# A change to a kernel

A Trainium2 kernel in raw Bass. Each change is traced through the code before it is run; then its result is given, and at the end why.

## The inputs

From the reference program:

~~~python
kernel_name = 'mk_adj_seq_d1_adj_r2_2232e3'
_drawn_inputs = setup_inputs
def setup_inputs(seed: int=0):
    np.random.seed(seed)
    _w = jnp.asarray
    def _rec_inputs():
        import jax
        import jax.numpy as jnp
        _gk = jax.random.key(seed)
        x = -0.0005207 + 1.001 * jax.random.normal(jax.random.fold_in(_gk, 1), (64, 128, 256), jnp.float32)
        _a = jax.random.bernoulli(jax.random.fold_in(_gk, 2), 0.0625, (64, 128, 128))
        _a = jnp.logical_or(_a, jnp.swapaxes(_a, -1, -2))
        _a = jnp.logical_or(_a, jnp.eye(128, dtype=bool))
        adj = _a.astype(jnp.int32)
        return (x, adj)
    x, adj = _rec_inputs()
    def _L0_gnn_setup():
        import jax, jax.numpy as jnp
        import numpy as np
        B, S, D, H = (2, 1024, 256, 8)
        HD = D // H
        EPS = 1e-05
        def _ln(x, g, b):
            mu = jnp.mean(x, axis=-1, keepdims=True)
            var = jnp.mean((x - mu) ** 2, axis=-1, keepdims=True)
            return (x - mu) * jax.lax.rsqrt(var + EPS) * g + b
        key = jax.random.key(seed)
        ks = jax.random.split(key, 16)
        x = jax.random.normal(ks[0], (B, S, D), dtype=jnp.float32)
        adj = jax.random.randint(ks[1], (B, S, S), 0, 2, dtype=jnp.int32)
        adj = adj.at[:, jnp.arange(S), jnp.arange(S)].set(1)
        edge_attr = jax.random.normal(ks[2], (B, S, S), dtype=jnp.float32)
        sc = 1.0 / np.sqrt(D)
        p = lambda k, shp: jax.random.normal(k, shp, dtype=jnp.float32) * sc
        return {'x': x, 'adj_matrix': adj, 'edge_attr_matrix': edge_attr, 'ln1_g': jnp.ones((D,)), 'ln1_b': jnp.zeros((D,)), 'ln2_g': jnp.ones((D,)), 'ln2_b': jnp.zeros((D,)), 'wq': p(ks[3], (D, D)), 'bq': jnp.zeros((D,)), 'wk': p(ks[4], (D, D)), 'bk': jnp.zeros((D,)), 'wv': p(ks[5], (D, D)), 'bv': jnp.zeros((D,)), 'wo': p(ks[6], (D, D)), 'bo': jnp.zeros((D,)), 'w1': p(ks[7], (D, 4 * D)), 'b1': jnp.zeros((4 * D,)), 'w2': p(ks[8], (4 * D, D)), 'b2': jnp.zeros((D,))}
    _L0_gnn_all = _L0_gnn_setup()
    _L0_gnn_in = {k: v for k, v in _L0_gnn_all.items() if k in ('ln1_g', 'ln1_b', 'ln2_g', 'ln2_b', 'wq', 'bq', 'wk', 'bk', 'wv', 'bv', 'wo', 'bo', 'w1', 'b1', 'w2', 'b2')}
    del _L0_gnn_all
    return {'x': x, 'adj': adj, 'L0_gnn_ln1_g': _L0_gnn_in['ln1_g'], 'L0_gnn_ln1_b': _L0_gnn_in['ln1_b'], 'L0_gnn_ln2_g': _L0_gnn_in['ln2_g'], 'L0_gnn_ln2_b': _L0_gnn_in['ln2_b'], 'L0_gnn_wq': _L0_gnn_in['wq'], 'L0_gnn_bq': _L0_gnn_in['bq'], 'L0_gnn_wk': _L0_gnn_in['wk'], 'L0_gnn_bk': _L0_gnn_in['bk'], 'L0_gnn_wv': _L0_gnn_in['wv'], 'L0_gnn_bv': _L0_gnn_in['bv'], 'L0_gnn_wo': _L0_gnn_in['wo'], 'L0_gnn_bo': _L0_gnn_in['bo'], 'L0_gnn_w1': _L0_gnn_in['w1'], 'L0_gnn_b1': _L0_gnn_in['b1'], 'L0_gnn_w2': _L0_gnn_in['w2'], 'L0_gnn_b2': _L0_gnn_in['b2']}
def setup_inputs(seed=0):
    import zlib
    import numpy as np
    out = dict(_drawn_inputs(seed))
    spreads = {'L0_gnn_ln1_g': (1.0, 0.2),
     'L0_gnn_ln1_b': (0.0, 0.1),
     'L0_gnn_ln2_g': (1.0, 0.2),
     'L0_gnn_ln2_b': (0.0, 0.1),
     'L0_gnn_bq': (0.0, 0.267),
     'L0_gnn_bk': (0.0, 0.8),
     'L0_gnn_bv': (0.0, 0.1),
     'L0_gnn_bo': (0.0, 0.1),
     'L0_gnn_b1': (0.0, 0.1),
     'L0_gnn_b2': (0.0, 0.1)}
    factors = {}
    for name, (base, spread) in spreads.items():
        noise = np.random.default_rng([zlib.crc32(name.encode()), seed]).standard_normal(out[name].shape)
        drawn = base * np.exp(spread * noise) if base else spread * noise
        out[name] = jnp.asarray(drawn.astype(out[name].dtype))
    for name, factor in factors.items():
        out[name] = (out[name] * factor).astype(out[name].dtype)
    return out
~~~

## The kernel

This version passes the check below. Parts that the changes do not touch are left out, as marked.

~~~python
from contextlib import ExitStack
import concourse.bass as bass
from concourse import mybir
ALU = mybir.AluOpType
ACT = mybir.ActivationFunctionType
F32 = mybir.dt.float32
F32R = mybir.dt.float32r
I32 = mybir.dt.int32
P = 128
D = 256
DC = D // P
NH = 8
HD = D // NH
HC = P // HD
FF = 4 * D
# ... lines 16 to 21 stand in the diff
UNIT = 8
def gnn_layer(nc, x, adj, ln1_g, ln1_b, ln2_g, ln2_b, wq, bq, wk, bk, wv, bv, wo, bo, w1, b1, w2, b2, out):
    NG = x.shape[0] // GG
    xs = x.rearrange("b s d -> (b s) d")
    adjs = adj.rearrange("b s t -> (b s) t")
    outs = out.rearrange("b s d -> (b s) d")
    ROWS = T // UNIT
    with ExitStack() as ctx:
        def sb(name, shape, dt=F32):
            return ctx.enter_context(nc.sbuf_tensor(name, shape, dt))
        def sem(name):
            return ctx.enter_context(nc.semaphore(name))
# ... lines 34 to 39 left out
        bias_col = sb("bias_col", [P, 3 * DC + FC])
        bq_scaled = sb("bq_scaled", [P, DC])
        bo_row = sb("bo_row", [P, D])
        b2_row = sb("b2_row", [P, D])
        ident = sb("ident", [P, P])
# ... lines 45 to 52 left out
        mv1 = sb("mv1", [P, GG, 2])
        ve1 = sb("ve1", [P, GG])
        rs1 = sb("rs1", [P, GG])
        nx = sb("nx", [P, GG, D])
        nxT_hi = sb("nxT_hi", [P, DC, T], F32R)
        nxT_lo = sb("nxT_lo", [P, DC, T], F32R)
        qT = sb("qT", [P, DC, T])
        kT = sb("kT", [P, DC, T])
        v = sb("v", [P, GG, D])
# ... lines 62 to 68 stand in the diff
        probT = sb("probT", [P, NH, P])
        rT = sb("rT", [P, DC, P])
        oT = sb("oT", [P, DC, P])
        oT_hi = sb("oT_hi", [P, DC, P], F32R)
        oT_lo = sb("oT_lo", [P, DC, P], F32R)
        x1 = sb("x1", [P, GG, D])
        st2 = sb("st2", [P, GG, 6])
        mv2 = sb("mv2", [P, GG, 2])
# ... lines 77 to 94 stand in the diff
        s_bcol, d_bcol, s_bo, d_bo = sem("s_bcol"), sem("d_bcol"), sem("s_bo"), sem("d_bo")
        d_st1, d_mv1, p_ve1, p_rs1, d_nx = sem("d_st1"), sem("d_mv1"), sem("p_ve1"), sem("p_rs1"), sem("d_nx")
        s_nxT, a_nxT, d_nxT = sem("s_nxT"), sem("a_nxT"), sem("d_nxT")
        s_qk, a_qk, s_v, d_v = sem("s_qk"), sem("a_qk"), sem("s_v"), sem("d_v")
        d_adj, d_bias, p_xbo = sem("d_adj"), sem("d_bias"), sem("p_xbo")
        s_score, d_score, a_prob = sem("s_score"), sem("d_score"), sem("a_prob")
        s_probT, a_probT, d_probT = sem("s_probT"), sem("a_probT"), sem("d_probT")
        d_rinv, d_rwide, s_rT, a_rT = sem("d_rinv"), sem("d_rwide"), sem("s_rT"), sem("a_rT")
        s_oT, d_oT, a_oThi, d_oTlo = sem("s_oT"), sem("d_oT"), sem("a_oThi"), sem("d_oTlo")
        s_proj, d_x1, d_st2, d_mv2 = sem("s_proj"), sem("d_x1"), sem("d_st2"), sem("d_mv2")
        p_ve2, p_rs2, d_n2, p_x1b2 = sem("p_ve2"), sem("p_rs2"), sem("d_n2"), sem("p_x1b2")
        s_n2T, a_n2T, d_n2T = sem("s_n2T"), sem("a_n2T"), sem("d_n2T")
        s_up, a_h, d_hhi, d_hlo, s_down, d_y = (sem("s_up"), sem("a_h"), sem("d_hhi"), sem("d_hlo"),
                                                sem("s_down"), sem("d_y"))
        PER = UNIT // GG
        HALF = UNIT // DC
        def wait(eng, semaphore, value):
            if not isinstance(value, int) or value > 0:
                eng.wait_ge(semaphore, value)
        def split_product(psum, w, n_from, n_to, a_hi, a_lo, k, first, last, skip=False):
            for t, (l, r) in enumerate(((lo[w], a_hi), (hi[w], a_lo), (hi[w], a_hi))):
                mm = nc.tensor.matmul(psum, l[:, k, n_from:n_to], r, start=first and t == 0, stop=last and t == 2)
            return mm
        def split_product_rows(psum, a_hi, a_lo, w, k, first, last, skip=False):
            for t, (l, r) in enumerate(((a_hi, lo[w]), (a_lo, hi[w]), (a_hi, hi[w]))):
                mm = nc.tensor.matmul(psum, l, r[:, k, :], start=first and t == 0, stop=last and t == 2,
# ... lines 121 to 133 stand in the diff
                sp.dma_start(x_in[:, :, :], xs[bass.ds(g * ROWS, T), :].rearrange("(j p) d -> p j d", p=P)).then_inc(dma_x, 16)
            def load_adj(g):
                sp.dma_start(adj_in[:, :, :], adjs[bass.ds(g * ROWS, T), :].rearrange("(j p) d -> p j d", p=P)).then_inc(dma_adj, 16)
            load_x(0)
            with nc.allow_non_contiguous_dma(reason="vectors onto partitions, once"):
                for n, vec in enumerate((ln1_g, ln1_b, ln2_g, ln2_b)):
                    sp.dma_start(ln_cols[:, n, :], vec.rearrange("(k p) -> p k", p=P)).then_inc(dma_small, 16)
                for n, vec in enumerate((bq, bk, bv, b1)):
                    k = vec.shape[0] // P
                    sp.dma_start(bias_in[:, DC * n:DC * n + k], vec.rearrange("(k p) -> p k", p=P)).then_inc(dma_small, 16)
            for dst, vec in ((bo_row, bo), (b2_row, b2)):
                sp.dma_start(dst[:, :], vec.rearrange("(a d) -> a d", a=1).to_broadcast([P, D])).then_inc(dma_small, 16)
            for n, w in (("wq", wq), ("wk", wk), ("wv", wv)):
                sp.dma_start(raw[n][:, :, :], w.rearrange("(k p) n -> p k n", p=P)).then_inc(dma_qkv, 16)
# ... lines 148 to 175 stand in the diff
        def _(pool):
            pool.memset(ident[:, :], 0.0).then_inc(p_const, 1)
            pool.memset(eps_t[:, :], EPS).then_inc(p_const, 1)
            pool.memset(mhalf[:, :], -0.5).then_inc(p_const, 1)
            pool.wait_ge(p_const, 3)
            pool.affine_select(out=ident[:, :], in_=ident[:, :], compare_op=ALU.not_equal, fill=1.0, base=0,
                               pattern=[[-1, P]], channel_multiplier=1).then_inc(p_ident, 1)
            def rstd(mv, ve, rs, js, d_mv, p_ve, p_rs, at, inc):
                j0, j1 = js
                pool.wait_ge(d_mv, at)
                pool.tensor_tensor(ve[:, j0:j1], mv[:, j0:j1, 1], eps_t[:, j0:j1], ALU.add).then_inc(p_ve, inc)
                pool.wait_ge(p_ve, at)
# ... lines 188 to 213 stand in the diff
            pe.wait_ge(dma_small, 160)
            pe.wait_ge(dma_qkv, 48)
            pe.wait_ge(dma_rest, 48)
            col = 0
            for n, ln_b, chunks in (("wq", 1, DC), ("wk", 1, DC), ("wv", 1, DC), ("w1", 3, FC)):
                for m in range(chunks):
                    for k in range(DC):
                        mm = nc.tensor.matmul(att[:, 0, col:col + 1], raw[n][:, k, m * P:(m + 1) * P],
                                              ln_cols[:, ln_b, k:k + 1], start=(k == 0), stop=(k == DC - 1))
                    col += 1
            mm.then_inc(s_bcol, 1)
            pe.wait_ge(d_bcol, 1)
            for k in range(DC):
                mm = nc.tensor.matmul(att[:, 1, 0:D], bias_col[:, 2 * DC + k:2 * DC + k + 1].to_broadcast([P, P]),
# ... lines 228 to 236 stand in the diff
                    mm = nc.tensor.transpose(step[:, k, j * P:(j + 1) * P], nx[:, j, k * P:(k + 1) * P], ident[:, :])
                mm.then_inc(s_nxT, HALF)
            def project_qk(ga, m):
                if m == 0:
# ... lines 241 to 285 stand in the diff
                    p0 = (hh % HC) * HD
                    mm = nc.tensor.matmul(att[p0:p0 + HD, 3, (hh // HC) * P:(hh // HC + 1) * P],
                                          v[:, j, hh * HD:(hh + 1) * HD], probT[:, hh, :], start=True, stop=True,
                                          tile_position=(0, p0))
                mm.then_inc(s_oT, PER)
            def project_out(g, j):
                pe.wait_ge(a_rT, g + PER * (j + 1))
                pe.wait_ge(d_oTlo, g + PER * (j + 1))
                for k in range(DC):
# ... lines 295 to 365 stand in the diff
            act.wait_ge(dma_small, 160)
            act.wait_ge(dma_qkv, 48)
            for n in ("wq", "wk", "wv"):
                for k in range(DC):
                    w = act.activation(hi[n][:, k, :], raw[n][:, k, :], ACT.Identity, scale=ln_cols[:, 0, k:k + 1])
# ... lines 371 to 373 left out
            for k in range(DC):
                w = act.activation(hi["w1"][:, k, :], raw["w1"][:, k, :], ACT.Identity, scale=ln_cols[:, 2, k:k + 1])
            w.then_inc(a_whi, 1)
            act.copy(hi["w2"][:, :, :], raw["w2"][:, :, :]).then_inc(a_whi, 1)
            def nxT_high(ga, k):
                act.wait_ge(s_nxT, ga + HALF * (k + 1))
# ... lines 380 to 390 stand in the diff
                act.copy(n2T_hi[:, k, :], step[:, k, :]).then_inc(a_n2T, HALF)
            def gelu(gc, c):
                act.wait_ge(s_up, gc + c + 1)
                if c >= 2:
                    act.wait_ge(d_hlo, gc + c - 1)
                act.activation(h[:, c % 2, :], step[:, c % 2, :], ACT.Gelu,
                               bias=bias_col[:, 3 * DC + c:3 * DC + c + 1]).then_inc(a_h, 1)
            def softmax(g, j):
# ... lines 399 to 410 stand in the diff
                act.wait_ge(d_oT, g + PER * (j + 1))
                act.copy(oT_hi[:, :, :], oT[:, :, :]).then_inc(a_oThi, PER)
            act.wait_ge(d_bcol, 2)
            for k in range(DC):
# ... lines 415 to 450 stand in the diff
            def low(out_, full, high):
                return dve.tensor_tensor(out_, full, high.bitcast(F32), ALU.subtract)
            def ln_stats(src, st, mv, js, d_st, d_mv, at, inc):
# ... lines 454 to 456 left out
                dve.wait_ge(d_st, at)
# ... lines 458 to 461 left out
            def ln1_stats(ga):
                dve.wait_ge(dma_x, 2 * ga + 16)
                ln_stats(x_in, st1, mv1, range(GG), d_st1, d_mv1, ga + UNIT, UNIT)
            def ln1_apply(ga):
                dve.wait_ge(p_rs1, ga + UNIT)
                for j in range(GG):
                    i = dve.tensor_scalar(nx[:, j, :], x_in[:, j, :], mv1[:, j, 0:1], rs1[:, j:j + 1],
                                          ALU.subtract, ALU.mult)
                i.then_inc(d_nx, UNIT)
# ... lines 471 to 479 stand in the diff
                dve.scalar_tensor_tensor(out=adj_e[:, :, :], in0=adj_in[:, :, :], scalar=0.1, in1=adj_in[:, :, :],
                                         op0=ALU.mult, op1=ALU.mult).then_inc(d_adj, HALF)
                dve.wait_ge(d_adj, ga + UNIT)
                dve.scalar_tensor_tensor(out=edge_bias[:, :, :], in0=adj_m[:, :, :], scalar=MASKED, in1=adj_e[:, :, :],
                                         op0=ALU.mult, op1=ALU.add).then_inc(d_bias, UNIT)
            def score_max(g, j):
# ... lines 486 to 495 left out
            def sums_inverse(g, j):
                dve.wait_ge(a_prob, g + PER * (j + 1))
                dve.reciprocal(rinv[:, :], lsum[:, :]).then_inc(d_rinv, PER)
                dve.wait_ge(d_rinv, g + PER * (j + 1))
                dve.tensor_copy(r_wide[:, :].rearrange("p (h d) -> p h d", h=NH),
                                rinv[:, :].unsqueeze(2).to_broadcast([P, NH, HD])).then_inc(d_rwide, PER)
            def probT_out(g, j):
                dve.wait_ge(s_probT, g + PER * (j + 1))
                dve.tensor_copy(probT[:, 4:8, :], att[:, 1, :].rearrange("p (h q) -> p h q", h=4)).then_inc(d_probT, PER)
            def normalise(g, j):
                dve.wait_ge(s_oT, g + PER * (j + 1))
                dve.wait_ge(a_rT, g + PER * (j + 1))
                dve.tensor_tensor(oT[:, :, :], att[:, 3, 0:D].rearrange("p (c q) -> p c q", c=DC), rT[:, :, :],
                                  ALU.mult).then_inc(d_oT, PER)
                dve.wait_ge(a_oThi, g + PER * (j + 1))
                low(oT_lo[:, :, :], oT[:, :, :], oT_hi[:, :, :]).then_inc(d_oTlo, PER)
            def residual(g, j):
                dve.wait_ge(p_xbo, g + PER * (j + 1))
                wait(dve, p_x1b2, g - UNIT + PER * (j + 1))
                dve.wait_ge(s_proj, g + PER * (j + 1))
                dve.tensor_tensor(x1[:, j, :], att[:, 2, D:2 * D], x_bo[:, j, :], ALU.add).then_inc(d_x1, PER)
                dve.wait_ge(d_x1, g + PER * (j + 1))
                ln_stats(x1, st2, mv2, (j,), d_st2, d_mv2, g + PER * (j + 1), PER)
            def ln2_apply(g, j):
                dve.wait_ge(p_rs2, g + PER * (j + 1))
                dve.tensor_scalar(n2[:, j, :], x1[:, j, :], mv2[:, j, 0:1], rs2[:, j:j + 1], ALU.subtract,
                                  ALU.mult).then_inc(d_n2, PER)
            def n2T_low(gc, k):
                dve.wait_ge(a_n2T, gc + HALF * (k + 1))
# ... lines 525 to 543 stand in the diff
                dve.wait_ge(a_whi, m + 1)
                for k in range(DC):
# ... lines 546 to 548 left out
            ln1_apply(0)
            dve.wait_ge(s_bcol, 1)
            dve.tensor_tensor(bias_col[:, :], att[:, 0, 0:3 * DC + FC], bias_in[:, :], ALU.add).then_inc(d_bcol, 1)
            dve.wait_ge(d_bcol, 1)
            dve.tensor_scalar(bq_scaled[:, :], bias_col[:, 0:DC], SCALE, None, ALU.mult).then_inc(d_bcol, 1)
            dve.wait_ge(s_bo, 1)
            dve.tensor_tensor(bo_row[:, :], att[:, 1, 0:D], bo_row[:, :], ALU.add).then_inc(d_bo, 1)
            for k in range(DC):
                nxT_low(0, k)
# ... lines 558 to 615 stand in the diff
_OUTS = [((64, 128, 256), 'float32')]
def kernel(**inputs):
# ... lines 618 to 634 left out
~~~

## The check

Each version is built for the chip and then run in the instruction-level simulator with its race detector on. The run must end, and the outputs must be finite and agree with the reference within bounds. A version can fail by a data race, a semaphore race, a deadlock, NaN or inf, wrong values, a read of memory that it has not written, or a refusal by the build. The simulator fills memory that was never written with NaN and refuses most reads of bytes that still belong to an earlier tile.

## Change 1, to the kernel above

~~~diff
--- before.py
+++ after.py
@@ -16,6 +16,7 @@
 FC = FF // P
 GG = 4
 T = GG * P
+HB = 4
 EPS = 1e-5
 SCALE = float(HD) ** -0.5
 MASKED = 1e30
@@ -62,7 +63,7 @@
         x_bo = sb("x_bo", [P, GG, D])
         sneg = sb("sneg", [P, NH, P])
         mneg = sb("mneg", [P, NH])
-        prob = sb("prob", [P, NH, P])
+        prob = sb("prob", [P, 2, NH, P])
         lsum = sb("lsum", [P, NH])
         rinv = sb("rinv", [P, NH])
         r_wide = sb("r_wide", [P, D])
@@ -77,18 +78,18 @@
         ve2 = sb("ve2", [P, GG])
         rs2 = sb("rs2", [P, GG])
         n2 = sb("n2", [P, GG, D])
-        x1_b2 = sb("x1_b2", [P, GG, D])
+        x1_b2 = sb("x1_b2", [P, 2 * GG * D])
         n2T_hi = sb("n2T_hi", [P, DC, T], F32R)
         n2T_lo = sb("n2T_lo", [P, DC, T], F32R)
         h = sb("h", [P, 2, T])
-        h_hi = sb("h_hi", [P, 2, T], F32R)
-        h_lo = sb("h_lo", [P, 2, T], F32R)
+        h_hi = sb("h_hi", [P, HB, T], F32R)
+        h_lo = sb("h_lo", [P, HB, T], F32R)
         y = sb("y", [P, GG, D])
         att = ctx.enter_context(nc.psum_tensor("att", [P, 4, 512], F32))
         step = ctx.enter_context(nc.psum_tensor("step", [P, 2, 512], F32))
         mlp = ctx.enter_context(nc.psum_tensor("mlp", [P, 2, 512], F32))
         dma_small, dma_qkv, dma_rest = sem("dma_small"), sem("dma_qkv"), sem("dma_rest")
-        d_alone, sp_alone = sem("d_alone"), sem("sp_alone")
+        d_alone, sp_alone, p_alone = sem("d_alone"), sem("sp_alone"), sem("p_alone")
         dma_x, dma_adj, dma_out = sem("dma_x"), sem("dma_adj"), sem("dma_out")
         p_ident, p_const = sem("p_ident"), sem("p_const")
         a_whi, d_wlo = sem("a_whi"), sem("d_wlo")
@@ -121,13 +122,14 @@
                                       skip_group_check=skip)
             return mm
         block = ctx.enter_context(nc.Block())
+        FIRST, LAST = 3, NG - 2
         def pipeline(eng, body):
-            body(0, a=True, c=False)
-            with eng.Fori(UNIT, UNIT * (NG - 3) + 1, UNIT) as base:
-                body(base)
-            body(UNIT * (NG - 2), load=False)
-            body(UNIT * (NG - 1), a=False, load=False)
-            body(UNIT * NG, a=False, b=False, load=False)
+            for i in range(FIRST):
+                body(UNIT * i, lambda k: 0 <= i + k < NG)
+            with eng.Fori(UNIT * FIRST, UNIT * LAST + 1, UNIT) as base:
+                body(base, lambda k: True)
+            for i in range(LAST + 1, NG + 2):
+                body(UNIT * i, lambda k: 0 <= i + k < NG)
         @block.sync
         def _(sp):
             def load_x(g):
@@ -148,28 +150,20 @@
             load_adj(0)
             for n, w in (("wo", wo), ("w1", w1), ("w2", w2)):
                 sp.dma_start(raw[n][:, :, :], w.rearrange("(k p) n -> p k n", p=P)).then_inc(dma_rest, 16)
-            sp.wait_ge(d_nx, UNIT)
-            sp.wait_ge(p_xbo, UNIT)
-            load_x(UNIT)
-            sp.wait_ge(d_bias, UNIT)
-            load_adj(UNIT)
-            def body(base, a=True, b=True, c=True, load=True):
-                if c:
-                    wait(sp, d_y, base)
+            def body(base, has):
+                if has(1):
+                    sp.wait_ge(d_nx, base + UNIT)
+                    sp.wait_ge(p_xbo, base + UNIT)
                     sp.sem_inc(sp_alone, 1)
-                    sp.dma_start(outs[bass.ds((base - UNIT) * ROWS, T), :].rearrange("(j p) d -> p j d", p=P),
+                    load_x(base + UNIT)
+                    sp.wait_ge(d_bias, base + UNIT)
+                    sp.sem_inc(sp_alone, 1)
+                    load_adj(base + UNIT)
+                if has(-2):
+                    sp.wait_ge(d_y, base - UNIT)
+                    sp.sem_inc(sp_alone, 1)
+                    sp.dma_start(outs[bass.ds((base - 2 * UNIT) * ROWS, T), :].rearrange("(j p) d -> p j d", p=P),
                                  y[:, :, :]).then_inc(dma_out, 16)
-                if load:
-                    sp.wait_ge(d_nx, base + 2 * UNIT)
-                    sp.wait_ge(p_xbo, base + 2 * UNIT)
-                    sp.sem_inc(sp_alone, 1)
-                    if c:
-                        sp.wait_ge(dma_out, 2 * base)
-                    sp.sem_inc(sp_alone, 1)
-                    load_x(base + 2 * UNIT)
-                    sp.wait_ge(d_bias, base + 2 * UNIT)
-                    sp.sem_inc(sp_alone, 1)
-                    load_adj(base + 2 * UNIT)
             pipeline(sp, body)
             sp.wait_ge(dma_out, 16 * NG)
         @block.gpsimd
@@ -188,26 +182,42 @@
                 pool.tensor_tensor(rs[:, j0:j1], ve[:, j0:j1], mhalf[:, j0:j1], ALU.pow).then_inc(p_rs, inc)
             def add_bo(ga, j):
                 wait(pool, d_x1, ga - UNIT + PER * (j + 1))
+                pool.wait_ge(dma_x, 2 * ga + 16)
                 pool.tensor_tensor(x_bo[:, j, :], x_in[:, j, :], bo_row[:, :], ALU.add).then_inc(p_xbo, PER)
+            def add_b2(g, j):
+                pool.wait_ge(d_x1, g + PER * (j + 1))
+                wait(pool, d_y, g - UNIT)
+                pool.sem_inc(p_alone, 1)
+                pool.tensor_tensor(x1_b2[:, bass.ds(((g // UNIT) % 2) * (GG * D) + j * D, D)], x1[:, j, :],
+                                   b2_row[:, :], ALU.add).then_inc(p_x1b2, PER)
+            def rstd2(g, j):
+                rstd(mv2, ve2, rs2, (j, j + 1), d_mv2, p_ve2, p_rs2, g + PER * (j + 1), PER)
             rstd(mv1, ve1, rs1, (0, GG), d_mv1, p_ve1, p_rs1, UNIT, UNIT)
             pool.wait_ge(d_bo, 1)
-            pool.wait_ge(dma_x, 16)
             for j in range(GG):
                 add_bo(0, j)
-            def body(base, a=True, b=True, c=True, load=True):
-                for j in range(GG):
-                    if b:
-                        rstd(mv2, ve2, rs2, (j, j + 1), d_mv2, p_ve2, p_rs2, base + PER * (j + 1), PER)
-                    if j == 1 and a:
-                        rstd(mv1, ve1, rs1, (0, GG), d_mv1, p_ve1, p_rs1, base + 2 * UNIT, UNIT)
-                if b:
-                    for j in range(GG):
-                        if j == 0:
-                            wait(pool, d_y, base)
-                        pool.tensor_tensor(x1_b2[:, j, :], x1[:, j, :], b2_row[:, :], ALU.add).then_inc(p_x1b2, PER)
-                if a:
-                    for j in range(GG):
-                        add_bo(base + UNIT, j)
+            def body(base, has):
+                if has(-1):
+                    rstd2(base - UNIT, 3)
+                    if has(0):
+                        add_bo(base, 3)
+                    add_b2(base - UNIT, 3)
+                if has(0):
+                    rstd2(base, 0)
+                if has(1):
+                    rstd(mv1, ve1, rs1, (0, GG), d_mv1, p_ve1, p_rs1, base + 2 * UNIT, UNIT)
+                    add_bo(base + UNIT, 0)
+                if has(0):
+                    rstd2(base, 1)
+                    add_b2(base, 0)
+                    add_b2(base, 1)
+                if has(1):
+                    add_bo(base + UNIT, 1)
+                if has(0):
+                    rstd2(base, 2)
+                    add_b2(base, 2)
+                if has(1):
+                    add_bo(base + UNIT, 2)
             pipeline(pool, body)
         @block.tensor
         def _(pe):
@@ -228,9 +238,9 @@
                                       raw["wo"][:, k, :], start=(k == 0), stop=(k == DC - 1))
             mm.then_inc(s_bo, 1)
             pe.wait_ge(p_ident, 1)
-            def nx_transpose(ga, k, free, at):
-                if free is not None:
-                    wait(pe, free, at)
+            def nx_transpose(ga, k, freed=None):
+                if freed is not None:
+                    pe.wait_ge(a_h, freed)
                 if k == 0:
                     pe.wait_ge(d_nx, ga + UNIT)
                 for j in range(GG):
@@ -241,45 +251,47 @@
                     pe.wait_ge(d_nxT, ga + UNIT)
                 if m >= 2:
                     pe.wait_ge(a_qk, ga + PER * (m - 1))
-                w, c0 = ("wq", "wk")[m // DC], (m % DC) * P
+                w, c0 = ("wq", "wk")[m % 2], (m // 2) * P
                 for k in range(DC):
                     mm = split_product(step[:, m % 2, :], w, c0, c0 + P, nxT_hi[:, k, :], nxT_lo[:, k, :], k,
                                        k == 0, k == DC - 1)
                 mm.then_inc(s_qk, PER)
-            def project_v(ga, j):
-                if j < 2:
-                    pe.wait_ge(a_qk, ga + PER * (j + 3))
-                else:
-                    pe.wait_ge(d_v, ga + PER * (j - 1))
+            def project_v(g, j):
+                if j == 3:
+                    pe.wait_ge(a_rT, g + PER * 2)
+                to = att[:, 2 if j == 3 else 3, D:2 * D]
                 for k in range(DC):
-                    mm = split_product_rows(step[:, j % 2, 0:D], nxT_hi[:, k, j * P:(j + 1) * P],
+                    mm = split_product_rows(to, nxT_hi[:, k, j * P:(j + 1) * P],
                                             nxT_lo[:, k, j * P:(j + 1) * P], "wv", k, k == 0, k == DC - 1)
                 mm.then_inc(s_v, PER)
             def scores(g, j):
-                if j == 0:
-                    pe.wait_ge(a_qk, g + UNIT)
-                wait(pe, d_x1, g + PER * j)
+                wait(pe, d_x1, g + PER * (j - 1))
                 for hh in range(NH):
+                    if j == 0 and hh % HC == 0:
+                        pe.wait_ge(a_qk, g + 2 * PER * (hh // HC + 1))
                     r0 = (hh % HC) * HD
                     mm = nc.tensor.matmul(att[:, hh % 4, (hh // 4) * P:(hh // 4 + 1) * P],
                                           qT[r0:r0 + HD, hh // HC, j * P:(j + 1) * P],
                                           kT[r0:r0 + HD, hh // HC, j * P:(j + 1) * P], start=True, stop=True,
                                           tile_position=(r0, 0))
                 mm.then_inc(s_score, PER)
-            def prob_transpose(g, j):
-                pe.wait_ge(d_score, g + PER * (j + 1))
+            def prob_transpose(g, j, others):
+                if others is not None:
+                    pe.wait_ge(d_score, others)
+                else:
+                    pe.wait_ge(d_x1, g + PER * j)
                 for half in range(2):
                     pe.wait_ge(a_prob, g + PER * j + half + 1)
                     for i in range(4):
-                        mm = nc.tensor.transpose(att[:, half, i * P:(i + 1) * P], prob[:, 4 * half + i, :], ident[:, :])
+                        mm = nc.tensor.transpose(att[:, half, i * P:(i + 1) * P], prob[:, j % 2, 4 * half + i, :],
+                                                 ident[:, :])
                     mm.then_inc(s_probT, 1)
                 pe.wait_ge(d_rwide, g + PER * (j + 1))
                 for c in range(DC):
                     mm = nc.tensor.transpose(att[:, 2, c * P:(c + 1) * P], r_wide[:, c * P:(c + 1) * P], ident[:, :])
                 mm.then_inc(s_rT, PER)
-            def weigh_values(g, j):
-                if j == 0:
-                    pe.wait_ge(d_v, g + UNIT)
+            def weigh_values(g, j, last_v):
+                pe.wait_ge(d_v, last_v)
                 pe.wait_ge(a_probT, g + PER * (j + 1))
                 pe.wait_ge(d_probT, g + PER * (j + 1))
                 for hh in range(NH):
@@ -295,71 +307,129 @@
                     mm = split_product_rows(att[:, 2, D:2 * D], oT_hi[:, k, :], oT_lo[:, k, :], "wo", k,
                                             k == 0, k == DC - 1)
                 mm.then_inc(s_proj, PER)
-            def n2_transpose(gc, k, free, at):
-                pe.wait_ge(free, at)
+            def n2_transpose(gc, k, freed):
+                if freed is not None:
+                    pe.wait_ge(a_h, freed)
                 if k == 0:
                     pe.wait_ge(d_n2, gc + UNIT)
                 for j in range(GG):
                     mm = nc.tensor.transpose(step[:, k, j * P:(j + 1) * P], n2[:, j, k * P:(k + 1) * P], ident[:, :])
                 mm.then_inc(s_n2T, HALF)
-            def mlp_up(gc, c):
+            def mlp_up(gc, c, projected=None):
                 if c == 0:
                     pe.wait_ge(d_n2T, gc + UNIT)
-                if c >= 2:
+                if projected is not None:
+                    pe.wait_ge(a_qk, projected)
+                elif c >= 2:
                     pe.wait_ge(a_h, gc + c - 1)
                 for k in range(DC):
                     mm = split_product(step[:, c % 2, :], "w1", c * P, (c + 1) * P, n2T_hi[:, k, :], n2T_lo[:, k, :], k,
                                        k == 0, k == DC - 1)
                 mm.then_inc(s_up, 1)
             def mlp_down(gc, c):
+                if c == 0:
+                    wait(pe, d_y, gc)
                 pe.wait_ge(d_hlo, gc + c + 1)
                 for j in range(GG):
                     mm = split_product_rows(mlp[:, j // 2, (j % 2) * D:(j % 2 + 1) * D],
-                                            h_hi[:, c % 2, j * P:(j + 1) * P], h_lo[:, c % 2, j * P:(j + 1) * P],
+                                            h_hi[:, c % HB, j * P:(j + 1) * P], h_lo[:, c % HB, j * P:(j + 1) * P],
                                             "w2", c, c == 0 and j % 2 == 0, c == FC - 1, skip=True)
                 mm.then_inc(s_down, 1)
             pe.wait_ge(d_wlo, 3)
             for k in range(DC):
-                nx_transpose(0, k, None, 0)
+                nx_transpose(0, k)
             for m in range(2 * DC):
                 project_qk(0, m)
-            for j in range(GG):
-                project_v(0, j)
             pe.wait_ge(d_wlo, 6)
             pe.wait_ge(d_bo, 1)
-            up, down = lambda c: ("up", c), lambda c: ("down", c)
-            FILL = [
-                [[("n2T", 0), ("n2T", 1)], [up(0)], [up(1)], [down(0), up(2)]],
-                [[down(1), up(3)], [down(2), up(4)], [down(3)], [up(5)]],
-                [[down(4), up(6)], [down(5), up(7)], [down(6)], [("nxT", 0), ("nxT", 1)]],
-                [[down(7), ("qk", 0)], [("qk", 1)], [("qk", 2)], [("qk", 3)] + [("v", j) for j in range(GG)]],
-            ]
-            def body(base, a=True, b=True, c=True, load=True):
-                def fill(kinds):
-                    for kind, n in kinds:
-                        if kind == "n2T" and c:
-                            if b:
-                                n2_transpose(base - UNIT, n, d_v, base + PER * (n + 3))
-                            else:
-                                n2_transpose(base - UNIT, n, a_h, base - 2 * UNIT + FC - 1 + n)
-                        if kind == "up" and c:
-                            mlp_up(base - UNIT, n)
-                        if kind == "down" and c:
-                            mlp_down(base - UNIT, n)
-                        if kind == "nxT" and a:
-                            if c:
-                                nx_transpose(base + UNIT, n, a_h, base - UNIT + FC - 1 + n)
-                            else:
-                                nx_transpose(base + UNIT, n, d_v, base + PER * (n + 3))
-                        if kind == "qk" and a:
-                            project_qk(base + UNIT, n)
-                        if kind == "v" and a:
-                            project_v(base + UNIT, n)
-                for j in range(GG):
-                    for stage, filling in zip((scores, prob_transpose, weigh_values, project_out), FILL[j]):
-                        if b:
-                            stage(base, j)
-                        fill(filling)
+            def body(base, has):
+                before, ahead, two_ago = base - UNIT, base + UNIT, base - 2 * UNIT
+                def after_scores(j):
+                    return base + PER * (j + 1) if has(0) else None
+                if has(0):
+                    scores(base, 0)
+                if has(-2):
+                    mlp_up(two_ago, 5, base + UNIT if has(0) else None)
+                    mlp_up(two_ago, 6, base + UNIT if has(0) else None)
+                if has(-1):
+                    prob_transpose(before, 3, after_scores(0))
+                if has(-2):
+                    mlp_down(two_ago, 3)
+                if has(0):
+                    if not has(-1):
+                        pe.wait_ge(d_score, base + PER)
+                    project_v(base, 0)
+                if has(-1):
+                    weigh_values(before, 3, base + PER if has(0) else base)
+                if has(-2):
+                    mlp_down(two_ago, 4)
+                if has(-1):
+                    project_out(before, 3)
+                if has(-2):
+                    mlp_up(two_ago, 7)
+                if has(0):
+                    if not has(-1):
+                        pe.wait_ge(d_v, base + PER)
+                    scores(base, 1)
+                if has(-2):
+                    mlp_down(two_ago, 5)
+                if has(-1):
+                    for k in range(DC):
+                        n2_transpose(before, k, base - 2 * UNIT + 7 + k if has(-2) else None)
+                if has(0):
+                    prob_transpose(base, 0, after_scores(1))
+                if has(-2):
+                    mlp_down(two_ago, 6)
+                if has(0):
+                    project_v(base, 1)
+                    weigh_values(base, 0, base + 2 * PER)
+                if has(-2):
+                    mlp_down(two_ago, 7)
+                if has(-1):
+                    mlp_up(before, 0)
+                if has(0):
+                    project_out(base, 0)
+                if has(-1):
+                    mlp_up(before, 1)
+                if has(0):
+                    scores(base, 2)
+                if has(-1):
+                    mlp_up(before, 2)
+                    mlp_up(before, 3)
+                if has(0):
+                    prob_transpose(base, 1, after_scores(2))
+                if has(-1):
+                    mlp_down(before, 0)
+                if has(0):
+                    project_v(base, 3)
+                    project_v(base, 2)
+                    weigh_values(base, 1, base + UNIT)
+                if has(-1):
+                    mlp_down(before, 1)
+                if has(0):
+                    project_out(base, 1)
+                if has(-1):
+                    mlp_up(before, 4)
+                if has(0):
+                    scores(base, 3)
+                if has(1):
+                    nx_transpose(ahead, 0, before + 5 if has(-1) else None)
+                    nx_transpose(ahead, 1)
+                if has(-1):
+                    mlp_down(before, 2)
+                if has(0):
+                    prob_transpose(base, 2, after_scores(3))
+                if has(1):
+                    project_qk(ahead, 0)
+                if has(0):
+                    weigh_values(base, 2, base + UNIT)
+                if has(1):
+                    project_qk(ahead, 1)
+                if has(0):
+                    project_out(base, 2)
+                if has(1):
+                    project_qk(ahead, 2)
+                    project_qk(ahead, 3)
             pipeline(pe, body)
         @block.scalar
         def _(act):
@@ -380,11 +450,11 @@
                 act.copy(nxT_hi[:, k, :], step[:, k, :]).then_inc(a_nxT, HALF)
             def qk_out(ga, m):
                 act.wait_ge(s_qk, ga + PER * (m + 1))
-                if m < DC:
-                    i = act.activation(qT[:, m, :], step[:, m % 2, :], ACT.Identity, bias=bq_scaled[:, m:m + 1],
-                                       scale=SCALE)
+                c = m // 2
+                if m % 2 == 0:
+                    i = act.activation(qT[:, c, :], step[:, 0, :], ACT.Identity, bias=bq_scaled[:, c:c + 1], scale=SCALE)
                 else:
-                    i = act.activation(kT[:, m - DC, :], step[:, m % 2, :], ACT.Identity, bias=bias_col[:, m:m + 1])
+                    i = act.activation(kT[:, c, :], step[:, 1, :], ACT.Identity, bias=bias_col[:, DC + c:DC + c + 1])
                 i.then_inc(a_qk, PER)
             def n2T_high(gc, k):
                 act.wait_ge(s_n2T, gc + HALF * (k + 1))
@@ -399,12 +469,13 @@
                 for half in range(2):
                     act.wait_ge(d_score, g + PER * j + half + 1)
                     for hh in range(4 * half, 4 * half + 4):
-                        i = act.activation(prob[:, hh, :], sneg[:, hh, :], ACT.Exp, bias=mneg[:, hh:hh + 1],
+                        i = act.activation(prob[:, j % 2, hh, :], sneg[:, hh, :], ACT.Exp, bias=mneg[:, hh:hh + 1],
                                            scale=-1.0, accum_out=lsum[:, hh:hh + 1])
                     i.then_inc(a_prob, 1)
             def probT_out(g, j):
                 act.wait_ge(s_probT, g + PER * j + 1)
                 act.copy(probT[:, 0:4, :], att[:, 0, :].rearrange("p (h q) -> p h q", h=4)).then_inc(a_probT, PER)
+            def rT_out(g, j):
                 act.wait_ge(s_rT, g + PER * (j + 1))
                 act.copy(rT[:, :, :], att[:, 2, 0:D].rearrange("p (c q) -> p c q", c=DC)).then_inc(a_rT, PER)
             def oT_high(g, j):
@@ -415,36 +486,58 @@
                 nxT_high(0, k)
             for m in range(2 * DC):
                 qk_out(0, m)
-            def body(base, a=True, b=True, c=True, load=True):
-                for j in range(GG):
-                    gc, ga = base - UNIT, base + UNIT
-                    if c and j == 0:
-                        for k in range(DC):
-                            n2T_high(gc, k)
-                    if b:
-                        softmax(base, j)
-                    if a and j == 3:
-                        qk_out(ga, 0)
-                    if b:
-                        probT_out(base, j)
-                    if c and j < 3:
-                        gelu(gc, (0, 3, 6)[j])
-                    if c and j in (1, 2):
-                        gelu(gc, (0, 4, 7)[j])
-                    if a and j == 3:
-                        qk_out(ga, 1)
-                    if b:
-                        oT_high(base, j)
-                    if c and j < 2:
-                        gelu(gc, (1, 5)[j])
-                    if c and j == 0:
-                        gelu(gc, 2)
-                    if a and j == 2:
-                        for k in range(DC):
-                            nxT_high(ga, k)
-                    if a and j == 3:
-                        qk_out(ga, 2)
-                        qk_out(ga, 3)
+            def body(base, has):
+                before, ahead, two_ago = base - UNIT, base + UNIT, base - 2 * UNIT
+                if has(0):
+                    softmax(base, 0)
+                if has(-1):
+                    probT_out(before, 3)
+                    rT_out(before, 3)
+                if has(-2):
+                    gelu(two_ago, 5)
+                if has(-1):
+                    oT_high(before, 3)
+                if has(-2):
+                    gelu(two_ago, 6)
+                    gelu(two_ago, 7)
+                if has(0):
+                    softmax(base, 1)
+                    probT_out(base, 0)
+                if has(-1):
+                    n2T_high(before, 0)
+                    n2T_high(before, 1)
+                if has(0):
+                    rT_out(base, 0)
+                    oT_high(base, 0)
+                if has(-1):
+                    gelu(before, 0)
+                    gelu(before, 1)
+                if has(0):
+                    softmax(base, 2)
+                    probT_out(base, 1)
+                    rT_out(base, 1)
+                if has(-1):
+                    gelu(before, 2)
+                if has(0):
+                    oT_high(base, 1)
+                if has(-1):
+                    gelu(before, 3)
+                    gelu(before, 4)
+                if has(1):
+                    nxT_high(ahead, 0)
+                    nxT_high(ahead, 1)
+                if has(0):
+                    softmax(base, 3)
+                    probT_out(base, 2)
+                    rT_out(base, 2)
+                if has(1):
+                    qk_out(ahead, 0)
+                if has(0):
+                    oT_high(base, 2)
+                if has(1):
+                    qk_out(ahead, 1)
+                    qk_out(ahead, 2)
+                    qk_out(ahead, 3)
             pipeline(act, body)
         @block.vector
         def _(dve):
@@ -471,9 +564,9 @@
             def nxT_low(ga, k):
                 dve.wait_ge(a_nxT, ga + HALF * (k + 1))
                 low(nxT_lo[:, k, :], step[:, k, :], nxT_hi[:, k, :]).then_inc(d_nxT, HALF)
-            def v_out(ga, j):
-                dve.wait_ge(s_v, ga + PER * (j + 1))
-                dve.tensor_copy(v[:, j, :], step[:, j % 2, 0:D]).then_inc(d_v, PER)
+            def v_out(g, j):
+                dve.wait_ge(s_v, g + PER * ((0, 1, 3, 2)[j] + 1))
+                dve.tensor_copy(v[:, j, :], att[:, 2 if j == 3 else 3, D:2 * D]).then_inc(d_v, PER)
             def edges(ga):
                 dve.wait_ge(dma_adj, 2 * ga + 16)
                 dve.tensor_scalar(adj_m[:, :, :], adj_in[:, :, :], 0.0, 1.0, ALU.is_gt, ALU.subtract).then_inc(d_adj, HALF)
@@ -525,19 +618,19 @@
                 low(n2T_lo[:, k, :], step[:, k, :], n2T_hi[:, k, :]).then_inc(d_n2T, HALF)
             def h_split(gc, c):
                 dve.wait_ge(a_h, gc + c + 1)
-                if c >= 2:
-                    dve.wait_ge(s_down, gc + c - 1)
-                dve.tensor_copy(h_hi[:, c % 2, :], h[:, c % 2, :]).then_inc(d_hhi, 1)
+                if c >= HB:
+                    dve.wait_ge(s_down, gc + c - HB + 1)
+                dve.tensor_copy(h_hi[:, c % HB, :], h[:, c % 2, :]).then_inc(d_hhi, 1)
                 dve.wait_ge(d_hhi, gc + c + 1)
-                low(h_lo[:, c % 2, :], h[:, c % 2, :], h_hi[:, c % 2, :]).then_inc(d_hlo, 1)
-            def y_out(gc, load):
+                low(h_lo[:, c % HB, :], h[:, c % 2, :], h_hi[:, c % HB, :]).then_inc(d_hlo, 1)
+            def y_out(gc):
                 dve.wait_ge(s_down, gc + UNIT)
                 dve.wait_ge(p_x1b2, gc + UNIT)
-                if not load:
-                    wait(dve, dma_out, 2 * gc)
+                wait(dve, dma_out, 2 * gc)
                 for half in range(2):
+                    resid = x1_b2[:, bass.ds(((gc // UNIT) % 2) * (GG * D) + half * 2 * D, 2 * D)]
                     dve.tensor_tensor(y[:, 2 * half:2 * half + 2, :], mlp[:, half, :].rearrange("p (j d) -> p j d", j=2),
-                                      x1_b2[:, 2 * half:2 * half + 2, :], ALU.add).then_inc(d_y, HALF)
+                                      resid.rearrange("p (j d) -> p j d", j=2), ALU.add).then_inc(d_y, HALF)
             ln1_stats(0)
             dve.wait_ge(dma_small, 160)
             for m, n in enumerate(("wq", "wk", "wv")):
@@ -558,58 +651,90 @@
             edges(0)
             dve.wait_ge(a_whi, 4)
             low(lo["wo"][:, :, :], raw["wo"][:, :, :], hi["wo"][:, :, :]).then_inc(d_wlo, 1)
-            for j in range(GG):
-                v_out(0, j)
             dve.wait_ge(a_whi, 6)
             for k in range(DC):
                 i = dve.scalar_tensor_tensor(out=lo["w1"][:, k, :], in0=raw["w1"][:, k, :], scalar=ln_cols[:, 2, k:k + 1],
                                              in1=hi["w1"][:, k, :].bitcast(F32), op0=ALU.mult, op1=ALU.subtract)
             i.then_inc(d_wlo, 1)
             low(lo["w2"][:, :, :], raw["w2"][:, :, :], hi["w2"][:, :, :]).then_inc(d_wlo, 1)
-            def body(base, a=True, b=True, c=True, load=True):
-                gc, ga = base - UNIT, base + UNIT
-                for j in range(GG):
-                    if b:
-                        score_max(base, j)
-                    if c and j == 0:
-                        for k in range(DC):
-                            n2T_low(gc, k)
-                    if a and j == 1:
-                        ln1_stats(ga)
-                    if c and j == 2:
-                        h_split(gc, 5)
-                    if c and j == 3:
-                        y_out(gc, load)
-                    if b:
-                        sums_inverse(base, j)
-                    if a and j == 2:
-                        ln1_apply(ga)
-                    if b:
-                        probT_out(base, j)
-                    if c and j in (1, 2):
-                        h_split(gc, (0, 3, 6)[j])
-                    if b:
-                        normalise(base, j)
-                    if c and j < 3:
-                        h_split(gc, (0, 4, 7)[j])
-                    if b:
-                        residual(base, j)
-                    if c and j == 0:
-                        h_split(gc, 1)
-                    if a and j == 3:
-                        v_out(ga, 0)
-                        v_out(ga, 1)
-                    if b:
-                        ln2_apply(base, j)
-                    if c and j == 0:
-                        h_split(gc, 2)
-                    if a and j == 2:
-                        for k in range(DC):
-                            nxT_low(ga, k)
-                    if a and j == 3:
-                        v_out(ga, 2)
-                        v_out(ga, 3)
-                        edges(ga)
+            def body(base, has):
+                before, ahead, two_ago = base - UNIT, base + UNIT, base - 2 * UNIT
+                if has(0):
+                    score_max(base, 0)
+                if has(-1):
+                    probT_out(before, 3)
+                if has(0):
+                    v_out(base, 0)
+                if has(-1):
+                    normalise(before, 3)
+                if has(-2):
+                    h_split(two_ago, 5)
+                if has(-1):
+                    residual(before, 3)
+                if has(-2):
+                    h_split(two_ago, 6)
+                if has(0):
+                    sums_inverse(base, 0)
+                if has(-1):
+                    ln2_apply(before, 3)
+                if has(-2):
+                    h_split(two_ago, 7)
+                if has(0):
+                    score_max(base, 1)
+                    probT_out(base, 0)
+                if has(-1):
+                    n2T_low(before, 0)
+                    n2T_low(before, 1)
+                if has(0):
+                    v_out(base, 1)
+                    normalise(base, 0)
+                    sums_inverse(base, 1)
+                    residual(base, 0)
+                if has(1):
+                    ln1_stats(ahead)
+                if has(-1):
+                    h_split(before, 0)
+                if has(0):
+                    ln2_apply(base, 0)
+                if has(0):
+                    score_max(base, 2)
+                if has(-2):
+                    y_out(two_ago)
+                if has(0):
+                    probT_out(base, 1)
+                if has(-1):
+                    h_split(before, 1)
+                if has(0):
+                    v_out(base, 3)
+                    v_out(base, 2)
+                    normalise(base, 1)
+                if has(-1):
+                    h_split(before, 2)
+                if has(0):
+                    residual(base, 1)
+                    sums_inverse(base, 2)
+                    ln2_apply(base, 1)
+                if has(1):
+                    ln1_apply(ahead)
+                if has(0):
+                    score_max(base, 3)
+                if has(1):
+                    nxT_low(ahead, 0)
+                    nxT_low(ahead, 1)
+                if has(0):
+                    probT_out(base, 2)
+                if has(-1):
+                    h_split(before, 3)
+                if has(0):
+                    normalise(base, 2)
+                    sums_inverse(base, 3)
+                    residual(base, 2)
+                if has(-1):
+                    h_split(before, 4)
+                if has(0):
+                    ln2_apply(base, 2)
+                if has(1):
+                    edges(ahead)
             pipeline(dve, body)
 _INS = ['x', 'adj'] + ['L0_gnn_' + n for n in ('ln1_g', 'ln1_b', 'ln2_g', 'ln2_b', 'wq', 'bq', 'wk', 'bk', 'wv', 'bv',
                                               'wo', 'bo', 'w1', 'b1', 'w2', 'b2')]
~~~

### Trace

1. Hunks in order.
 - `HB = 4`. `prob` becomes [P,2,NH,P], `x1_b2` flat with two halves, `h_hi`/`h_lo` four slots. New semaphore `p_alone`.
 - `pipeline`: bodies 0..2, a loop, then bodies to NG+1.
 - SP: loads one group ahead, stores group i-2.
 - Pool: `add_bo`, `add_b2` and `rstd2` interleaved.
 - PE: `project_v` moves from `step` to `att` banks 3 and 2. `project_qk` order alternates q and k. New waits and a new body order.
 - ACT: `qk_out` remapped, `rT_out` split off, new order.
 - DVE: `v_out`, `h_split` and `y_out` changed, new order.

2. Trips. NG = 64/4 = 16, `FIRST, LAST = 3, NG - 2` = 3, 14. The loop runs bases 24..112, i = 3..14; i+1 ≤ 15 and i-2 ≥ 1, so `lambda k: True` is right throughout. Bodies 15, 16, 17 follow; body 17 has only has(-2), group 15. Every group is loaded, attended and stored once.

3. Index maps. `("wq", "wk")[m % 2]` with column `(m // 2) * P` matches `qk_out`: even m to qT chunk m//2, odd m to kT with bias DC+c. Scores of chunk c wait `g + 2 * PER * (hh // HC + 1)`, which is +4 or +8, so both q and k of that chunk are present. V order on PE is 0, 1, 3, 2; `(0, 1, 3, 2)[j]` gives positions 3 for j=2 and 2 for j=3. Banks agree.

4. Does `project_v` collide in bank 3 or 2?
 - v0: follows `prob_transpose(before, 3, ...)`, which waited d_score ≥ base+2, so DVE has finished the score banks. In body 0 the explicit `pe.wait_ge(d_score, base + PER)` does this. `weigh_values(before,3)` waits d_v ≥ base+2 before rewriting bank 3.
 - v1: follows a wait for scores 1; DVE normalised (before,3) earlier. `weigh_values(base,0)` waits base+4.
 - v3: bank 2, after `a_rT` ≥ base+4, so ACT has read rT(1). v2 then takes bank 3. `weigh_values(base,1)` waits base+8.
 
 Each accumulation group is finished before another start in its bank, so cleared bits do no harm.

5. Weaker wait `wait(pe, d_x1, g + PER * (j - 1))`. Scores 0 need residual (before,2), and that is what base-2 means. Scores 1 wait base, residual (before,3), issued after `project_out(before,3)`. Scores 2 and 3 likewise follow the newest projection. At base 0, scores 1 are covered by d_v ≥ 2, which DVE posts after score_max 0. Banks stay apart.

6. `step` banks.
 - up5 and up6 wait a_qk ≥ base+8; qk was the last user. up7 waits a_h two+6, gelu 5 on bank 1.
 - n2 transposes wait two+7 and two+8, gelu 6 and 7. In body 1 there is no wait, but scores already required a_qk ≥ 16.
 - up2..up4 wait the gelu two back.
 - nx transposes wait before+5: gelu 4 covers bank 0 and, earlier on ACT, gelu 3 on bank 1.
 - `project_qk` m=0 waits d_nxT.
 
 In bodies 16 and 17, up5 waits a_h gc+4 (gelu 3, bank 1). Nothing overlaps.

7. SBUF reuse around softmax. Softmax(1) rewrites prob[1] after `rT_out(before,3)`, whose s_rT follows all of that PE transpose; the other three j have the same shape. lsum: each `sums_inverse(j)` precedes the next score_max on DVE, and softmax waits d_score. r_wide is rewritten after a normalise that waited a_rT. rT and probT[:, 0:4] are rewritten on ACT after oT_high of the previous j, which follows d_oT. oT_hi: normalise(j) follows residual(j-1), which waited s_proj.

8. MLP slots. `h_split` c=4 waits s_down gc+1, c=7 waits gc+4, freeing slots 0..3. For c = 0..3 of the next group, a_h requires up(0), placed after down 7 on PE, and matmuls complete in order (the Trainium skill's TensorE page). h[0] and h[1] are reused after n2T_low, which is behind h_split 7. `mlp_down` 0 waits d_y ≥ gc, so the old sum has been read.

9. x1_b2 halves. `add_b2(base,*)` waits d_y ≥ base-8: group i-2, same parity, is consumed. `y_out` waits p_x1b2 gc+8. Residual waits p_x1b2 of the previous group before rewriting x1[j]. For base 16, d_y ≥ 8 means group 0, half 0: the same half.

10. Pool and SP. `add_bo(base,3)` waits d_x1 ≥ base and counts last; SP waits p_xbo ≥ base+8 and d_nx, so x_in is free. Pool's new `dma_x` wait precedes p_xbo, so the next dma_x increment is ordered behind it. Removing SP's dma_out wait leaves `wait(dve, dma_out, 2 * gc)` in y_out; the next store needs that d_y, so two stores never share the semaphore in flight.

11. Deadlock, middle trip.
 - down3 needs h_split 3 from the previous body. project_out(before,3) needs oT_high, behind gelu 5, behind up5, already issued.
 - n2 transpose 1 needs gelu 7, needing h_split 5 and up7, both before it.
 - h_split 7 needs down3.
 - Scores 2 need residual 0, behind sums_inverse 1 and softmax 1.
 - down(before,0) needs y_out(two), which needs down7, dma_out, and add_b2(two,3) from the previous body.
 - ln2_apply 1 needs rstd2 1, behind rstd mv1 and add_bo(ahead,0), which need x loaded; SP gets p_xbo from the body's first Pool work.
 - nx transpose needs gelu 4, which needs h_split 2 and up4.
 - qk2 and qk3 need qk_out 0 and 1; qk_out 1 follows oT_high 2, which needs weigh 2, before qk1 on PE.
 
 There is no cycle.

12. Tail and start. `prob_transpose(before,3,None)` in body 16 waits d_x1 g+6; `weigh_values` waits d_v ≥ base, complete. Startup moves V out; wv's low part is behind d_wlo ≥ 3.

13. Space. Growth is 16 KiB per partition: prob 4, x1_b2 4, h_hi 4, h_lo 4. The visible buffers plus six weights in three copies (72 KiB) come to roughly 186 KiB against about 208 usable.

14. Is the dynamic slice legal? Pool puts `pool.sem_inc(p_alone, 1)` between a register wait and its `bass.ds` operand; DVE's y_out puts nothing between `wait(dve, dma_out, 2 * gc)` and the add using `resid`. The SP code also separates such pairs. The Trainium skill does not say whether an add may carry both. The `//` and `%` on a loop value are of the same unknown kind. Printed lines give no refusal.

15. Weighing. No race, cycle or wrong index follows from the traced lines. The riskiest new access is `project_v` writing bank 3 between score reads and weighted sums, closed by `pe.wait_ge(d_v, last_v)` and the d_score wait before it. The residual doubt is the build's treatment of the register-offset operand in y_out. The forecast is a pass.

Verdict before the run: it passes the check (chance of passing: 77 in 100).

### Result

The version passed the check.

## Why change 1 passed

A near version failed with a data race:

~~~text
PsumBankConflict: PSUM bank conflict (core 0): DVE READ(att) and the earlier PE WRITE(att) both use PSUM bank 3, partitions 0-31, and nothing orders them: the earlier instruction is PE instruction #105 and engine DVE is only synchronized with PE instructions through #100.
Prior Instruction I-573 :  PE Matmult out=[dt.float32@att_set+1664:[[2048, 32], [1, 128]]] in=[dt.float32@probT_set+512:[[1024, 128], [1, 128]], dt.float32@v_set+128:[[1024, 128], [1, 32]]] start_tensor_calc=True stop_tensor_calc=True tile_size=(128, 32) tile_position=(0, 0) 
[cut]
~~~

From that version to this one (the hunks that bear on the fault; 4 others are left out):

~~~diff
--- before.py
+++ after.py
@@ -289,6 +291,6 @@
                     mm = nc.tensor.transpose(att[:, 2, c * P:(c + 1) * P], r_wide[:, c * P:(c + 1) * P], ident[:, :])
                 mm.then_inc(s_rT, PER)
-            def weigh_values(g, j):
-                pe.wait_ge(d_v, g + (PER * (j + 1) if j < 2 else UNIT))
+            def weigh_values(g, j, last_v):
+                pe.wait_ge(d_v, last_v)
                 pe.wait_ge(a_probT, g + PER * (j + 1))
                 pe.wait_ge(d_probT, g + PER * (j + 1))
@@ -359,5 +361,5 @@
                     project_v(base, 0)
                 if has(-1):
-                    weigh_values(before, 3)
+                    weigh_values(before, 3, base + PER if has(0) else base)
                 if has(-2):
                     mlp_down(two_ago, 4)
@@ -381,5 +383,5 @@
                 if has(0):
                     project_v(base, 1)
-                    weigh_values(base, 0)
+                    weigh_values(base, 0, base + 2 * PER)
                 if has(-2):
                     mlp_down(two_ago, 7)
@@ -402,5 +404,5 @@
                     project_v(base, 3)
                     project_v(base, 2)
-                    weigh_values(base, 1)
+                    weigh_values(base, 1, base + UNIT)
                 if has(-1):
                     mlp_down(before, 1)
~~~

Besides scores, bank 3 of `att` now holds two products: V from `project_v` (chunks 0, 1 and 2), in columns `D:2D`, and the weighted values from `weigh_values`, in columns 0 to 255. A PSUM conflict goes by bank and 32-partition quadrant, not by column (skill page on PSUM; the message applies it too). So PE may start `weigh_values` only after DVE's `v_out` has read the latest V there.

With PER = 2, `weigh_values(base, 0, base + 2 * PER)` waits for d_v ≥ base+4, which is `v_out(base, 1)`. The call for (before, 3) waits base+2, and the call for j = 1 waits base+8, past V chunk 2.

The near version waited `g + (PER * (j + 1) if j < 2 else UNIT)`. For j = 0 that is g+2, V chunk 0 alone, although PE had just put chunk 1 in bank 3. The message's PE write fits: `att_set+1664` = 3·512+128, `probT_set+512` is head 4, and `v_set+128` is chunk 0, head 4. That is `weigh_values(g, 0)`. The DVE read is likely `v_out(g, 1)`, since the message cuts off before naming it. By the same arithmetic the near calls for (before, 3) and (base, 1) waited only base and base+4, short of the needed base+2 and base+8; no run shows these.

On a chip. No chip run of this version is shown, and a pass in the simulator leaves that open.

The trace in hindsight. The forecast was right. Step 4 decided it: it gives the d_v thresholds base+2, base+4 and base+8 for bank 3, and step 15 names this access as the riskiest. One false step: 13, "The visible buffers plus six weights in three copies (72 KiB) come to roughly 186 KiB". The printed declarations add to about 99.5 KiB, so 171.5 KiB with the weights; the rest, such as `x_in` and `adj_in`, is declared in left-out lines. The growth of 16 KiB is correct. The result settles step 14's doubt: the build took the `bass.ds` operand after a register wait in `y_out`, and `//` and `%` on the loop value. It also confirms that the space suffices.

To carry over. When a matmul result is moved into a PSUM bank that another product shares, check that each later PE write to the bank waits for the reader of the newest result there, even where the columns are disjoint; recompute the count from the issue order, not from the chunk index.
